# A change to a kernel

A Trainium2 kernel in raw Bass. Each change is traced through the code before it is run; then its result is given, and at the end why.

## The inputs

From the reference program:

~~~python
kernel_name = 'mk_sandwich_d1_jaxref_r4_185ccd'
_drawn_inputs = setup_inputs
def setup_inputs(seed: int=0):
    np.random.seed(seed)
    _w = jnp.asarray
    def _L0_attn_setup():
        import jax, jax.numpy as jnp
        import numpy as np
        EMBED = 1024
        HEADS = 16
        HEAD_DIM = EMBED // HEADS
        ROT = 64
        B, S = (1, 512)
        MASK_VAL = -1000000000.0
        def _rotate_every_two(x):
            r = jnp.stack((x[..., 1::2], x[..., ::2]), axis=-1)
            return r.reshape(x.shape)
        def _fixed_pos_embedding(seq_len, rot_dim):
            inv_freq = 1.0 / 10000.0 ** (jnp.arange(0, rot_dim, 2, dtype=jnp.float32) / rot_dim)
            t = jnp.arange(seq_len, dtype=jnp.float32)
            sinusoid = jnp.einsum('i,j->ij', t, inv_freq)
            return (jnp.sin(sinusoid), jnp.cos(sinusoid))
        def _apply_rotary(x, sin, cos):
            sin = jnp.repeat(sin[None, :, None, :], 2, axis=3)
            cos = jnp.repeat(cos[None, :, None, :], 2, axis=3)
            return x * cos + _rotate_every_two(x) * sin
        key = jax.random.key(seed)
        ks = jax.random.split(key, 5)
        sc = 0.02
        return {'hidden_states': jax.random.normal(ks[0], (B, S, EMBED), jnp.float32), 'Wq': jax.random.normal(ks[1], (EMBED, EMBED), jnp.float32) * sc, 'Wk': jax.random.normal(ks[2], (EMBED, EMBED), jnp.float32) * sc, 'Wv': jax.random.normal(ks[3], (EMBED, EMBED), jnp.float32) * sc, 'Wo': jax.random.normal(ks[4], (EMBED, EMBED), jnp.float32) * sc}
    _L0_attn_in = _L0_attn_setup()
    def _L0_ffn_setup():
        import jax, jax.numpy as jnp
        import numpy as np
        ALPHA = 32
        R = 16
        SCALING = ALPHA / R
        key = jax.random.key(seed)
        k1, k2, k3, k4 = jax.random.split(key, 4)
        B_, S, D = (4, 512, 1024)
        H, r, O = (8, R, 1024)
        x = jax.random.normal(k1, (B_, S, D), dtype=jnp.float32)
        A = jax.random.normal(k2, (H, r, D), dtype=jnp.float32) * 0.02
        Bm = jax.random.normal(k3, (H, O, r), dtype=jnp.float32) * 0.02
        Wr = jax.random.normal(k4, (H, D), dtype=jnp.float32) * 0.02
        br = jnp.zeros((H,), dtype=jnp.float32)
        return {'x': x, 'A': A, 'B': Bm, 'Wr': Wr, 'br': br}
    _L0_ffn_in = _L0_ffn_setup()
    _d = {'L0_attn_hidden_states': _L0_attn_in['hidden_states'], 'L0_attn_Wq': _L0_attn_in['Wq'], 'L0_attn_Wk': _L0_attn_in['Wk'], 'L0_attn_Wv': _L0_attn_in['Wv'], 'L0_attn_Wo': _L0_attn_in['Wo'], 'L0_ffn_A': _L0_ffn_in['A'], 'L0_ffn_B': _L0_ffn_in['B'], 'L0_ffn_Wr': _L0_ffn_in['Wr'], 'L0_ffn_br': _L0_ffn_in['br']}
    _x0 = _d['L0_attn_hidden_states']
    _d['L0_attn_hidden_states'] = jax.random.normal(jax.random.fold_in(jax.random.key(seed), 1), (4, 512, 1024), dtype=_x0.dtype)
    del _x0
    return _d
def setup_inputs(seed=0):
    import zlib
    import numpy as np
    out = dict(_drawn_inputs(seed))
    spreads = {'L0_ffn_br': (0.0, 0.1)}
    factors = {}
    for name, (base, spread) in spreads.items():
        noise = np.random.default_rng([zlib.crc32(name.encode()), seed]).standard_normal(out[name].shape)
        drawn = base * np.exp(spread * noise) if base else spread * noise
        out[name] = jnp.asarray(drawn.astype(out[name].dtype))
    for name, factor in factors.items():
        out[name] = (out[name] * factor).astype(out[name].dtype)
    return out
~~~

## The kernel

This version passes the check below. Parts that the changes do not touch are left out, as marked.

~~~python
from contextlib import ExitStack
import concourse.bass as bass
from concourse import mybir
F32 = mybir.dt.float32
F32R = mybir.dt.float32r
ALU = mybir.AluOpType
ACT = mybir.ActivationFunctionType
AX = mybir.AxisListType
P = 128
EMBED = 1024
SEQ = 512
BATCHES = 4
# ... lines 13 to 15 left out
KC = EMBED // P
PAIRS = HEADS // 2
# ... lines 18 to 20 left out
UNITS = PAIRS * BATCHES
# ... lines 22 to 24 left out
TILES = TOKENS // P
EXPERTS = 8
RANK = 16
HR = EXPERTS * RANK
LOGITS = EXPERTS
WLT = 384
LN_STEPS = 4
ARW = HR + LOGITS
# ... lines 33 to 49 left out
def sandwich_kernel(nc, x, wqkv, wo, ar, bt, br, cos, sin, scratch, out):
    with ExitStack() as ctx:
        def sb(stack, name, shape, dt=F32):
            return stack.enter_context(nc.sbuf_tensor(name, shape, dt))
        def sem(name):
            return ctx.enter_context(nc.semaphore(name))
        bank = [ctx.enter_context(nc.psum_tensor(f"bank{i}", [P, 512], F32)) for i in range(8)]
        grp_ps = bank[0:2]
        sc_ps = bank[2:4]
        pt_ps = bank[4:6]
        o_ps = bank[6]
# ... lines 61 to 67 stand in the diff
        big_lo = sb(ctx, "big_lo", [P, 8192], F32R)
        xT_hi = big_hi[:, :].rearrange("p (b c t) -> p b c t", b=2, c=KC)
        xT_lo = big_lo[:, :].rearrange("p (b c t) -> p b c t", b=2, c=KC)
        w_raw = sb(ctx, "w_raw", [P, 3, EMBED])
# ... lines 72 to 86 left out
        ident = sb(ctx, "ident", [P, P])
        stats = sb(ctx, "stats", [P, 2, 6])
        mv = sb(ctx, "mv", [P, 2])
        hv = sb(ctx, "hv", [P, 1])
        lnv = sb(ctx, "lnv", [P, 1])
        r0 = sb(ctx, "r0", [P, 1])
# ... lines 93 to 98 stand in the diff
        q_hl = sb(sB, "q_hl", [P, 2, 2, SEQ], F32R)
        k_hh = sb(sB, "k_hh", [P, 2, 2, SEQ], F32R)
        k_lo = sb(sB, "k_lo", [P, 2, 2, SEQ], F32R)
        w_sum = sb(sB, "w_sum", [P, EMBED])
# ... lines 103 to 116 left out
        hold_hi = xin[:, 1, :].rearrange("p (c t) -> p c t", c=KC)
        hold_lo = xn[:, 1, :].rearrange("p (c t) -> p c t", c=KC)
# ... lines 119 to 126 stand in the diff
        x1 = sb(sC, "x1", [P, 2, EMBED])
        x1_last = sb(sC, "x1_last", [P, EMBED])
        ar_raw = sb(sC, "ar_raw", [P, KC, ARW])
        br_sb = sb(sC, "br_sb", [P, ARW])
        ar_hl = sb(sC, "ar_hl", [P, KC, 2 * ARW], F32R)
        ar_hi = ar_hl[:, :, 0:ARW]
# ... lines 133 to 138 stand in the diff
        lexp = sb(sC, "lexp", [P, LOGITS])
        lsum = sb(sC, "lsum", [P, 1])
        linv = sb(sC, "linv", [P, 1])
        score = sb(sC, "score", [P, LOGITS])
        wlow = sb(sC, "wlow", [P, HR])
        wlT_hi = sb(sC, "wlT_hi", [P, P], F32R)
        wlT_lo = sb(sC, "wlT_lo", [P, P], F32R)
        res = sb(sC, "res", [P, 2, EMBED])
# ... lines 147 to 152 left out
        ln_stat = sem("ln_stat")
        ln_dve = sem("ln_dve")
        ln_act = sem("ln_act")
        normed = sem("normed")
# ... lines 157 to 160 left out
        v_hi_done = sem("v_hi_done")
        v_lo_done = sem("v_lo_done")
# ... lines 163 to 188 left out
        ffn_in = sem("ffn_in")
# ... lines 190 to 195 left out
        xres_in = [sem(f"xres_in{i}") for i in range(2)]
# ... lines 197 to 203 stand in the diff
        low_done = sem("low_done")
        soft_dve = sem("soft_dve")
        br_zeroed = sem("br_zeroed")
        soft_exp = sem("soft_exp")
        wlow_done = sem("wlow_done")
        wlt_done = sem("wlt_done")
        wlT_hi_done = sem("wlT_hi_done")
# ... lines 211 to 221 stand in the diff
        last_add = sem("last_add")
        out_out = [sem(f"out_out{i}") for i in range(2)]
# ... lines 224 to 226 left out
        def late(count, first):
            return not isinstance(count, int) or count >= first
# ... lines 229 to 246 left out
        def ahead_tile(u):
            return u + EARLY - 2
# ... lines 249 to 273 left out
        def final(t):
            return isinstance(t, int) and t == TILES - 1
# ... lines 276 to 282 stand in the diff
            return not isinstance(t, int) or 0 <= t < TILES
        def ln_first(t):
            return TILES + 3 * t - 1 if late(t, 2) else TILES + 2 * t
        def ln_second(t):
# ... lines 287 to 298 stand in the diff
                if not isinstance(n, int) or n >= EARLY:
                    sp.wait_ge(normed, n)
                elif n >= 4:
                    sp.wait_ge(normed, n - 3)
                dst, loaded, _ = x_buffer(n)
                sp.dma_start(dst, x[bass.ds(n * P, P), :]).then_inc(loaded, 16)
# ... lines 305 to 408 left out
            for h in range(2):
                sp.wait_ge(o_out[h], 16 * UNITS)
            def turn(t, i):
# ... lines 412 to 418 stand in the diff
                    sp.wait_ge(res_done, t - 1)
                    sp.dma_start(out[bass.ds((t - 2) * P, P), :], res[:, i, :]).then_inc(out_out[i], 16)
# ... lines 421 to 424 left out
            with sp.Fori(2, TILES - 4, 2) as t:
                turn(t, 0)
# ... lines 427 to 433 stand in the diff
            pool.memset(ident[:, :], 0.0).then_inc(consts, 1)
            pool.memset(mask[:, :], 0.0).then_inc(consts, 1)
            pool.wait_ge(consts, 2)
            pool.affine_select(out=ident[:, :], in_=ident[:, :], compare_op=ALU.not_equal, fill=1.0,
                               base=0, pattern=[[-1, P]], channel_multiplier=1).then_inc(consts, 1)
            diag = mask[:, SEQ - P:SEQ]
            pool.affine_select(out=diag, in_=diag, compare_op=ALU.is_ge, fill=MASKED,
                               base=0, pattern=[[-1, P]], channel_multiplier=1).then_inc(consts, 1)
# ... lines 442 to 492 left out
            def oT_low(t, i):
                pool.wait_ge(oT_hi_done, t + 1)
                pool.tensor_tensor(oT_lo[:, i, :, :], oT[:, i, :, :], oT_hi[:, i, :, :].bitcast(F32), ALU.subtract
# ... lines 496 to 508 stand in the diff
                turn(t, 0)
# ... lines 510 to 520 stand in the diff
                act.wait_ge(ln_dve, LN_STEPS * n + 1)
# ... lines 522 to 530 stand in the diff
                act.wait_ge(ln_dve, LN_STEPS * (n + 1))
                if isinstance(n, int) and 2 <= n < EARLY:
                    act.wait_ge(tr_done, x_fill((n - 2) // 4, 2 * ((n - 2) % 4) + 1) + 1)
                normal(xn[:, n % 2 if isinstance(n, int) and n < EARLY else 0, :], x_buffer(n)[0]).then_inc(normed, 1)
            def x_chunk(batch, c):
                act.wait_ge(tr_done, x_fill(batch, c) + 1)
                dst = xT_hi[:, batch % 2, 4 * (c % 2):4 * (c % 2) + 4, P * (c // 2):P * (c // 2) + P]
# ... lines 538 to 608 left out
            def slot(pair, b, half, ahead=False):
# ... lines 610 to 615 left out
                for s in range(STEPS):
# ... lines 617 to 652 left out
                    if isinstance(u, int) and u == UNITS + 1:
                        if s == 1:
                            oT_high(2, 0, 32)
# ... lines 656 to 679 stand in the diff
            def oT_high(t, i, count):
                act.wait_ge(oT_in[i], count)
                if late(t, 2):
                    act.wait_ge(y_done, t - 1)
                act.activation(oT_hi[:, i, :, :], oT[:, i, :, :], ACT.Copy).then_inc(oT_hi_done, 1)
# ... lines 685 to 709 left out
            def x2T_high(t, k):
                act.wait_ge(x2t_done, 2 * t + k + 1)
                if late(t, 1) and k == 0:
                    act.wait_ge(low_done, t)
                act.activation(x2T_hi[:, 4 * k:4 * k + 4, :], x2_bank(t, k)[:, :].rearrange("p (c t) -> p c t", c=4),
                               ACT.Copy).then_inc(x2T_hi_done, 1)
# ... lines 716 to 730 stand in the diff
                act.activation(lexp[:, :], low[:, HR:ARW], ACT.Exp, bias=lmax[:, 0:1],
                               accum_out=lsum[:, 0:1]).then_inc(soft_exp, 1)
            def wlT_high(t):
                act.wait_ge(wlt_done, t + 1)
                if late(t, 1):
# ... lines 736 to 754 stand in the diff
                turn(t, 0)
                turn(t + 1, 1)
# ... lines 757 to 778 stand in the diff
            mixture(before, 0)
            ln_start(ln_third(last))
            mixture(last, 1)
            act.wait_ge(last_shift, 1)
            act.dma_start(out[last * P:TILES * P, half(1)], res[:, 1, half(1)]).then_inc(out_out[1], 16)
        @block.vector
        def _(dve):
# ... lines 786 to 815 stand in the diff
                ln_stats([tile[:, 0:512], tile[:, 512:1024]])
            def x_half(n, k):
                tile, loaded, count = x_buffer(n)
                dve.wait_ge(loaded, count)
                dve.bn_stats(stats[:, k, :], tile[:, 512 * k:512 * k + 512]).then_inc(ln_stat, 1)
# ... lines 821 to 885 left out
            def o_add(a, h):
# ... lines 887 to 889 left out
                dve.tensor_tensor(o_sum[:, h, :], o_ps[0:DH, :], o_low[:, :], ALU.add).then_inc(osum_done, 1)
            def first_slot():
# ... lines 892 to 901 stand in the diff
# ... lines 902 to 905 left out
            def slot(pair, b, half, ahead=False):
# ... lines 907 to 910 left out
                for s in range(STEPS):
# ... lines 912 to 933 left out
                    if real(u):
                        if s in (4, 5):
                            q_low(u, b, s - 4)
# ... lines 937 to 943 stand in the diff
                        if s == 1:
# ... lines 945 to 964 stand in the diff
                ln_variance(ln_first(t))
# ... lines 966 to 968 left out
            dve.tensor_reduce(sign[:, :], ident[:, 1:P:2], AX.X, ALU.add).then_inc(rope_set, 1)
            dve.wait_ge(rope_set, 1)
            dve.tensor_scalar(sign[:, :], sign[:, :], -2.0, 1.0, ALU.mult, ALU.add).then_inc(rope_set, 1)
            def next_variance(n):
                dve.wait_ge(ln_dve, LN_STEPS * n)
# ... lines 974 to 990 stand in the diff
            x_chunk(0, 4)
            x_half(4, 1)
# ... lines 993 to 1003 stand in the diff
                                     op0=ALU.mult, op1=ALU.add).then_inc(rope_set, 1)
            run_slots(dve, slot)
            def e_stats(t):
# ... lines 1007 to 1021 stand in the diff
                m = 5 * t
                dve.wait_ge(soft_exp, t + 1)
                dve.reciprocal(linv[:, :], lsum[:, :]).then_inc(soft_dve, 1)
                dve.wait_ge(soft_dve, m + 4)
                dve.tensor_scalar(score[:, :], lexp[:, :], linv[:, 0:1], SCORE_SCALE, ALU.mult, ALU.mult
                                  ).then_inc(soft_dve, 1)
                dve.wait_ge(soft_dve, m + 5)
                if late(t, 1):
                    dve.wait_ge(wlt_done, t)
                dve.tensor_tensor(wlow[:, :].rearrange("p (h r) -> p h r", h=EXPERTS),
                                  low[:, 0:HR].rearrange("p (h r) -> p h r", h=EXPERTS),
                                  score[:, :].rearrange("p (h o) -> p h o", o=1).to_broadcast([P, EXPERTS, RANK]),
                                  ALU.mult).then_inc(wlow_done, 1)
            def wlT_low(t):
# ... lines 1036 to 1071 stand in the diff
                turn(t, 0)
                turn(t + 1, 1)
# ... lines 1074 to 1118 stand in the diff
        def _(pe):
            def products(dst, terms, first, last):
                for n, (lhsT, rhs) in enumerate(terms):
# ... lines 1122 to 1226 left out
            def y_half(t, i, k, c0, c1):
                if k == 0 and c0 == 0 and c1 > c0:
                    if isinstance(t, int) and t == 0:
                        pe.wait_ge(rot_done, 2 * UNITS)
                    pe.wait_ge(oT_hi_done, t + 1)
                    pe.wait_ge(oT_lo_done, t + 1)
# ... lines 1233 to 1239 stand in the diff
                    pe.wait_ge(neg_done, STEPS * UNITS)
                for c in range(c0, c1):
                    if isinstance(t, int) and t == 0 and k == 0:
                        pe.wait_ge(wo_hi_done, c + 1)
                        pe.wait_ge(wo_lo_done, c + 1)
                    cols = slice(512 * k, 512 * k + 512)
                    last = products(y_ps[i][k][:, :], [(oT_hi[:, i, c, :], wo_hi[c][:, cols]),
                                                       (oT_lo[:, i, c, :], wo_hi[c][:, cols]),
# ... lines 1248 to 1255 stand in the diff
                for s in range(STEPS):
# ... lines 1257 to 1285 left out
            for n, count in enumerate((6, 7, 4, 0)):
                x_chunk(0, 2 * n)
                x_chunk(0, 2 * n + 1)
# ... lines 1289 to 1315 stand in the diff
                    if c % 4 == 0:
                        pe.wait_ge(x2T_hi_done, 2 * t + c // 4 + 1)
                        pe.wait_ge(x2T_lo_done, 2 * t + c // 4 + 1)
                    pe.matmul(o_ps[:, 0:2 * ARW], x2T_hi[:, c, :], ar_hl[:, c, :], start=c == 0, stop=False)
                    last = pe.matmul(o_ps[:, 0:ARW], x2T_lo[:, c, :], ar_hi[:, c, :], start=False, stop=c == KC - 1)
                last.then_inc(low_done, 1)
            def experts_half(t, k):
                if k == 0:
                    pe.wait_ge(wlT_hi_done, t + 1)
                    pe.wait_ge(wlT_lo_done, t + 1)
# ... lines 1326 to 1334 stand in the diff
                if k == 1:
                    last.then_inc(e_done, 1)
                elif final(t):
                    last.then_inc(last_e, 1)
                elif isinstance(t, int) and t == TILES - 2:
                    last.then_inc(before_e, 1)
            def experts(t):
                experts_half(t, 0)
                experts_half(t, 1)
            def low_turn(t):
                pe.wait_ge(wlow_done, t + 1)
                pe.transpose(o_ps[:, WLT:WLT + P], wlow[:, :], ident[:, :]).then_inc(wlt_done, 1)
            def keep_warm(count):
# ... lines 1348 to 1368 stand in the diff
                turn(t, 0)
                turn(t + 1, 1)
# ... lines 1371 to 1388 stand in the diff
def kernel(L0_attn_hidden_states, L0_attn_Wq, L0_attn_Wk, L0_attn_Wv, L0_attn_Wo, L0_ffn_A, L0_ffn_B, L0_ffn_Wr,
# ... lines 1390 to 1421 left out
~~~

## The check

Each version is built for the chip and then run in the instruction-level simulator with its race detector on. The run must end, and the outputs must be finite and agree with the reference within bounds. A version can fail by a data race, a semaphore race, a deadlock, NaN or inf, wrong values, a read of memory that it has not written, or a refusal by the build. The simulator fills memory that was never written with NaN and refuses most reads of bytes that still belong to an earlier tile.

## Change 1, to the kernel above

~~~diff
--- before.py
+++ after.py
@@ -61,7 +61,7 @@
         tr_ps = bank[7]
         y_ps = [grp_ps, sc_ps]
         sL = ExitStack()
-        spare = sb(sL, "spare", [P, 8192])
+        sb(sL, "below", [P, 8192])
         land = sb(sL, "land", [P, 8192])
         sL.close()
         big_hi = sb(ctx, "big_hi", [P, 8192], F32R)
@@ -93,6 +93,11 @@
         rr = sb(ctx, "rr", [P, 1])
         rstd = sb(ctx, "rstd", [P, 1])
         nmr = sb(ctx, "nmr", [P, 1])
+        rs1 = sb(ctx, "rs1", [P, 1])
+        nm1 = sb(ctx, "nm1", [P, 2])
+        rs2 = sb(ctx, "rs2", [P, 1])
+        nm2 = sb(ctx, "nm2", [P, 1])
+        nm3 = sb(ctx, "nm3", [P, 1])
         rstd_last = sb(ctx, "rstd_last", [P, 1])
         nmr_last = sb(ctx, "nmr_last", [P, 1])
         sB = ExitStack()
@@ -119,8 +124,6 @@
         sB.close()
         sC = ExitStack()
         xres = land[:, EMBED * (KC - 2):EMBED * KC].rearrange("p (i n) -> p i n", i=2)
-        z = spare[:, EMBED * (KC - 2):EMBED * (KC - 1)]
-        xn2 = spare[:, EMBED * (KC - 1):EMBED * KC]
         bt_raw = w_raw[:, 2, :]
         bt_hi = w_hi[:, 2, :]
         bt_lo = w_lo[:, 2, :]
@@ -133,6 +136,10 @@
         ar_lo = ar_hl[:, :, ARW:2 * ARW]
         x2T_hi = sb(sC, "x2T_hi", [P, KC, P], F32R)
         x2T_lo = sb(sC, "x2T_lo", [P, KC, P], F32R)
+        ones = sb(sC, "ones", [P, P])
+        ar_sum = sb(sC, "ar_sum", [P, ARW])
+        col_sum = sb(sC, "col_sum", [P, ARW])
+        base = sb(sC, "base", [P, ARW])
         low_lo = sb(sC, "low_lo", [P, ARW])
         low = sb(sC, "low", [P, ARW])
         lmax = sb(sC, "lmax", [P, 1])
@@ -197,7 +204,13 @@
         oT_hi_done = sem("oT_hi_done")
         oT_lo_done = sem("oT_lo_done")
         y_done = sem("y_done")
+        x1_half = sem("x1_half")
         x1_done = sem("x1_done")
+        ar_sum_done = sem("ar_sum_done")
+        col_done = sem("col_done")
+        col_read = sem("col_read")
+        base_done = sem("base_done")
+        shifted = sem("shifted")
         x2t_done = sem("x2t_done")
         x2T_hi_done = sem("x2T_hi_done")
         x2T_lo_done = sem("x2T_lo_done")
@@ -211,11 +224,11 @@
         wlT_lo_done = sem("wlT_lo_done")
         e_done = sem("e_done")
         res_done = sem("res_done")
-        last_y = sem("last_y")
-        last_z = sem("last_z")
+        y0_done = sem("y0_done")
         last_sum = sem("last_sum")
         last_shift = sem("last_shift")
-        last_xn = sem("last_xn")
+        before_norm = sem("before_norm")
+        before_add = sem("before_add")
         last_e = sem("last_e")
         before_e = sem("before_e")
         last_res = sem("last_res")
@@ -276,7 +289,11 @@
         def half(k):
             return slice(512 * k, 512 * k + 512)
         def x2_bank(t, k):
-            return grp_ps[0] if isinstance(t, int) and t >= TILES - 2 and k == 1 else tr_ps
+            return grp_ps[0] if final(t) and k == 1 else tr_ps
+        def x1_of(t, i):
+            return x1_last if final(t) else x1[:, i, :]
+        def mixed_by(t):
+            return TILES + t + 1
         def e_bank(t, k):
             return sc_ps[k] if final(t) else pt_ps[k]
         def tiled(t):
@@ -287,12 +304,6 @@
             return ln_first(t) + 1
         def ln_third(t):
             return 4 * TILES - 1 if isinstance(t, int) and t == TILES - 1 else TILES + 3 * t + 4
-        def of_last(n):
-            return isinstance(n, int) and n in (ln_first(TILES - 1), ln_second(TILES - 1), ln_third(TILES - 1))
-        def normed_by(n):
-            if isinstance(n, int) and n == ln_third(TILES - 3):
-                return ln_first(TILES - 1) + 1
-            return ln_first(TILES - 1) if isinstance(n, int) and n == ln_first(TILES - 1) else n + 1
         @block.sync
         def _(sp):
             def load_x(n):
@@ -412,7 +423,12 @@
                 more = tiled(t + 2) and not (isinstance(t, int) and t >= TILES - 2)
                 if more and late(t, 2):
                     load_oT(t + 2, i)
-                if final(t - 2):
+                if isinstance(t, int) and t == TILES:
+                    sp.wait_ge(before_add, 1)
+                    sp.dma_start(out[(t - 2) * P:(t - 1) * P, half(0)], res[:, i, half(0)]).then_inc(out_out[i], 16)
+                    sp.wait_ge(res_done, t - 1)
+                    sp.dma_start(out[(t - 2) * P:(t - 1) * P, half(1)], res[:, i, half(1)]).then_inc(out_out[i], 16)
+                elif final(t - 2):
                     sp.wait_ge(last_add, 1)
                     sp.dma_start(out[(TILES - 1) * P:TILES * P, half(0)], res[:, i, half(0)]).then_inc(out_out[i], 16)
                 elif tiled(t - 2):
@@ -427,7 +443,7 @@
                 turn(t + 1, 1)
             for t in range(TILES - 4, TILES + 2):
                 turn(t, t % 2)
-            sp.wait_ge(out_out[0], 16 * TILES // 2)
+            sp.wait_ge(out_out[0], 16 * TILES // 2 + 16)
             sp.wait_ge(out_out[1], 16 * TILES // 2 + 16)
         @block.gpsimd
         def _(pool):
@@ -496,13 +512,12 @@
                                    ).then_inc(oT_lo_done, 1)
             run_slots(pool, slot)
             def mixed(t, i):
-                pool.wait_ge(normed, normed_by(ln_third(t)))
+                pool.wait_ge(normed, mixed_by(t))
                 pool.tensor_tensor(res[:, i, :], res[:, i, :], x1[:, i, :], ALU.add).then_inc(res_done, 1)
             def turn(t, i):
-                if late(t, 3):
-                    mixed(t - 3, 1 - i)
                 if not final(t):
                     oT_low(t + 1, 1 - i)
+                mixed(t - 2, i)
             for t in range(2, 6):
                 turn(t, t % 2)
             with pool.Fori(6, TILES - 2, 2) as t:
@@ -510,11 +525,10 @@
                 turn(t + 1, 1)
             for t in range(TILES - 2, TILES):
                 turn(t, t % 2)
-            pool.wait_ge(last_z, 1)
-            pool.wait_ge(xres_in[1], 16 * TILES // 2)
-            pool.tensor_tensor(x1_last[:, half(0)], z[:, half(0)], xres[:, 1, half(0)], ALU.add).then_inc(x1_done, 1)
-            mixed(TILES - 3, 1)
-            mixed(TILES - 2, 0)
+            pool.wait_ge(before_norm, 1)
+            pool.tensor_tensor(res[:, 0, half(0)], res[:, 0, half(0)], x1[:, 0, half(0)], ALU.add).then_inc(before_add, 1)
+            pool.wait_ge(normed, mixed_by(TILES - 2))
+            pool.tensor_tensor(res[:, 0, half(1)], res[:, 0, half(1)], x1[:, 0, half(1)], ALU.add).then_inc(res_done, 1)
         @block.scalar
         def _(act):
             def ln_start(n):
@@ -522,9 +536,6 @@
                 act.activation(lnv[:, :], hv[:, :], ACT.Ln, scale=-2.0).then_inc(ln_act, 1)
                 act.wait_ge(ln_act, 2 * n + 1)
                 act.activation(r0[:, :], lnv[:, :], ACT.Exp, scale=-0.5).then_inc(ln_act, 1)
-            def ln_rstd(n):
-                ln_start(n)
-                act.wait_ge(ln_dve, LN_STEPS * n + LN_STEPS)
             def normal(dst, src, of_tile=(nmr, rstd)):
                 return act.activation(dst, src, ACT.Identity, bias=of_tile[0][:, 0:1], scale=of_tile[1][:, 0:1])
             def x_normal(n):
@@ -656,24 +667,15 @@
                         if s == 2:
                             ln_start(ln_first(0))
                         if s == 3:
-                            y_normal(0, 0)
                             act.wait_ge(ffn_in, 32)
                             act.activation(ar_hi, ar_raw[:, :, :], ACT.Copy).then_inc(ffn_hi_done, 1)
                             o_lower(u - 2, 1)
                         if s == 4:
                             ln_start(ln_second(0))
-                            x1_normal(0, 0)
                     if isinstance(u, int) and u == UNITS and s == 5:
                         act.wait_ge(bt_in, 16)
                         act.wait_ge(grp_done, 3 * UNITS)
                         act.activation(bt_hi, bt_raw, ACT.Copy).then_inc(bt_hi_done, 1)
-            def y_normal(t, i):
-                act.wait_ge(ln_dve, LN_STEPS * (ln_first(t) + 1))
-                normal(z[:, half(0)], y_ps[i][0][:, :])
-                normal(z[:, half(1)], y_ps[i][1][:, :]).then_inc(normed, 1)
-            def x1_normal(t, i):
-                act.wait_ge(ln_dve, LN_STEPS * (ln_second(t) + 1))
-                normal(xn2, x1[:, i, :]).then_inc(normed, 1)
             def wo_high(c):
                 act.wait_ge(wo_in[c], 16)
                 act.activation(wo_hi[c], wo_raw[c], ACT.Copy).then_inc(wo_hi_done, 1)
@@ -716,15 +718,17 @@
             def shift(dst):
                 return act.activation(dst, dst, ACT.Identity, bias=nmr_last[:, 0:1], scale=1.0)
             def mixture(t, i):
-                act.wait_ge(ln_dve, LN_STEPS * (ln_third(t) + 1))
+                act.wait_ge(shifted, t + 1)
                 if late(t, 2):
                     act.wait_ge(out_out[i], 8 * (t - i))
                 if final(t):
                     normal(res[:, i, half(0)], e_bank(t, 0)[:, :], (nmr_last, rstd_last)).then_inc(last_res, 1)
-                    act.wait_ge(last_sum, 2)
+                    act.wait_ge(last_sum, 1)
                     shift(res[:, i, half(1)]).then_inc(last_shift, 1)
                 else:
-                    normal(res[:, i, half(0)], e_bank(t, 0)[:, :])
+                    first = normal(res[:, i, half(0)], e_bank(t, 0)[:, :])
+                    if isinstance(t, int) and t == TILES - 2:
+                        first.then_inc(before_norm, 1)
                     normal(res[:, i, half(1)], e_bank(t, 1)[:, :]).then_inc(normed, 1)
             def logits_exp(t):
                 act.wait_ge(soft_dve, 5 * t + 3)
@@ -736,19 +740,18 @@
                     act.wait_ge(e_done, t)
                 act.activation(wlT_hi[:, :], o_ps[:, WLT:WLT + P], ACT.Copy).then_inc(wlT_hi_done, 1)
             def turn(t, i):
-                x2T_high(t - 2, 0)
-                if late(t, 3):
-                    mixture(t - 3, 1 - i)
-                x2T_high(t - 2, 1)
                 ln_start(ln_first(t - 1))
                 if not final(t):
                     oT_high(t + 1, 1 - i, 8 * (t + i) + 16)
-                y_normal(t - 1, 1 - i)
                 logits_exp(t - 2)
+                ln_start(ln_second(t - 1))
                 wlT_high(t - 2)
-                ln_start(ln_second(t - 1))
-                x1_normal(t - 1, 1 - i)
+                x2T_high(t - 1, 0)
                 ln_start(ln_third(t - 2))
+                x2T_high(t - 1, 1)
+                mixture(t - 2, i)
+            x2T_high(0, 0)
+            x2T_high(0, 1)
             for t in range(2, 6):
                 turn(t, t % 2)
             with act.Fori(6, TILES - 2, 2) as t:
@@ -757,22 +760,12 @@
             for t in range(TILES - 2, TILES):
                 turn(t, t % 2)
             last, before = TILES - 1, TILES - 2
-            x2T_high(before, 0)
             ln_start(ln_first(last))
-            x2T_high(before, 1)
-            act.wait_ge(ln_dve, LN_STEPS * (ln_first(last) + 1))
-            normal(z[:, half(0)], y_ps[1][0][:, :], (nmr_last, rstd_last)).then_inc(last_z, 1)
-            act.wait_ge(last_sum, 1)
-            shift(x1_last[:, half(1)]).then_inc(normed, 1)
-            mixture(TILES - 3, 1)
+            x2T_high(last, 0)
+            logits_exp(before)
+            x2T_high(last, 1)
             ln_start(ln_second(last))
-            logits_exp(before)
-            act.wait_ge(ln_dve, LN_STEPS * (ln_second(last) + 1))
-            normal(xn2[:, half(0)], x1_last[:, half(0)], (nmr_last, rstd_last)).then_inc(last_xn, 1)
-            normal(xn2[:, half(1)], x1_last[:, half(1)], (nmr_last, rstd_last)).then_inc(normed, 1)
             wlT_high(before)
-            x2T_high(last, 0)
-            x2T_high(last, 1)
             logits_exp(last)
             wlT_high(last)
             ln_start(ln_third(before))
@@ -786,30 +779,24 @@
             def ln_stats(src):
                 dve.bn_stats(stats[:, 0, :], src[0]).then_inc(ln_stat, 1)
                 dve.bn_stats(stats[:, 1, :], src[1]).then_inc(ln_stat, 1)
-            def layernorm(n, src):
-                ln_stats(src)
-                ln_variance(n)
-                ln_scale(n)
             def ln_variance(n):
                 dve.wait_ge(ln_stat, 3 * n + 2)
                 dve.sem_inc(gate_dve, 1)
                 dve.bn_aggr(mv[:, :], stats[:, :, :].rearrange("p a b -> p (a b)")).then_inc(ln_stat, 1)
                 dve.wait_ge(ln_stat, 3 * n + 3)
                 dve.tensor_scalar(hv[:, :], mv[:, 1:2], EPS, -0.5, ALU.add, ALU.mult).then_inc(ln_dve, 1)
-            def ln_scale(n):
+            def ln_scale(n, over=rstd, shift=nmr, read_by=None):
                 dve.wait_ge(ln_act, 2 * n + 2)
                 dve.wait_ge(ln_dve, LN_STEPS * n + 1)
                 dve.tensor_scalar(rr[:, :], r0[:, :], hv[:, 0:1], r0[:, 0:1], ALU.mult, ALU.mult).then_inc(ln_dve, 1)
-                over, shift = (rstd_last, nmr_last) if of_last(n) else (rstd, nmr)
-                if of_last(n):
-                    if n > ln_first(TILES - 1):
-                        dve.wait_ge(normed, normed_by(ln_first(TILES - 1) if n == ln_second(TILES - 1) else ln_second(TILES - 1)))
-                elif late(n, 1):
-                    dve.wait_ge(normed, normed_by(ln_third(TILES - 3)) if isinstance(n, int) and n == ln_third(TILES - 2) else n)
+                if read_by is not None:
+                    dve.wait_ge(normed, read_by)
                 dve.wait_ge(ln_dve, LN_STEPS * n + 2)
                 dve.tensor_scalar(over[:, :], rr[:, :], 1.5, r0[:, 0:1], ALU.add, ALU.mult).then_inc(ln_dve, 1)
                 dve.wait_ge(ln_dve, LN_STEPS * n + 3)
-                dve.tensor_scalar(shift[:, :], mv[:, 0:1], over[:, 0:1], -1.0, ALU.mult, ALU.mult).then_inc(ln_dve, 1)
+                dve.tensor_scalar(shift[:, 0:1], mv[:, 0:1], over[:, 0:1], -1.0, ALU.mult, ALU.mult).then_inc(ln_dve, 1)
+            def x_scale(n):
+                ln_scale(n, rstd, nmr, n if late(n, 1) else None)
             def x_stats(n):
                 tile, loaded, count = x_buffer(n)
                 dve.wait_ge(loaded, count)
@@ -892,10 +879,10 @@
                 x_half(6, 1)
                 ln_variance(6)
                 rotate(0, 0, 0)
-                ln_scale(6)
+                x_scale(6)
                 x_variance(7)
                 x_chunk(1, 0)
-                ln_scale(7)
+                x_scale(7)
                 x_chunk(1, 1)
                 q_low(0, 0, 0)
                 q_low(0, 0, 1)
@@ -937,7 +924,7 @@
                         if s == 7 and not leads:
                             k_low(u, b, 0)
                     if prepares(u, ahead) and s == 6:
-                        ln_scale(ahead_tile(u) + 1)
+                        x_scale(ahead_tile(u) + 1)
                     if ahead and s in HOLD_AT:
                         hold_chunk(u, HOLD_AT.index(s), half, ahead)
                     if isinstance(u, int) and u == UNITS + 1:
@@ -945,20 +932,40 @@
                             y_variance(0, 0)
                         if s == 3:
                             dve.memset(br_sb[:, 0:HR], 0.0).then_inc(br_zeroed, 1)
-                            ln_scale(ln_first(0))
-                            x1_sum(0, 0)
-                            dve.wait_ge(x1_done, 1)
-                            layernorm(ln_second(0), [x1[:, 0, 0:512], x1[:, 0, 512:1024]])
+                            dve.memset(ones[:, :], 1.0).then_inc(ar_sum_done, 1)
+                            y_scale(0, 0)
+                            x1_halves(0, 0)
+                            x1_stats(0, 0, 0)
+                            x1_stats(0, 0, 1)
+                            ln_variance(ln_second(0))
                             o_add(u - 2, 1)
+                            x1_scale(0)
                             dve.wait_ge(ffn_hi_done, 1)
                             dve.tensor_tensor(ar_lo, ar_raw[:, :, :], ar_hi.bitcast(F32), ALU.subtract
                                               ).then_inc(ffn_lo_done, 1)
-            def x1_sum(t, i):
-                dve.wait_ge(normed, normed_by(ln_first(t)))
+                            dve.tensor_reduce(ar_sum[:, :], ar_raw[:, :, :].rearrange("p c n -> p n c"), AX.X, ALU.add
+                                              ).then_inc(ar_sum_done, 1)
+            def half_stats(k, src):
+                dve.bn_stats(stats[:, k, :], src).then_inc(ln_stat, 1)
+            def y_scale(t, i):
+                ln_scale(ln_first(t), rs1, nm1[:, i:i + 1])
+            def x1_halves(t, i):
+                dve.wait_ge(ln_dve, LN_STEPS * (ln_first(t) + 1))
                 dve.wait_ge(xres_in[i], 8 * (t - i) + 16)
-                if late(t, 2):
+                if late(t, 2) and not final(t):
                     dve.wait_ge(res_done, t - 1)
-                dve.tensor_tensor(x1[:, i, :], z, xres[:, i, :], ALU.add).then_inc(x1_done, 1)
+                for k, read in enumerate((x1_half, x1_done)):
+                    dve.scalar_tensor_tensor(out=x1_of(t, i)[:, half(k)], in0=y_ps[i][k][:, :], scalar=rs1[:, 0:1],
+                                             in1=xres[:, i, half(k)], op0=ALU.mult, op1=ALU.add).then_inc(read, 1)
+            def x1_stats(t, i, k):
+                dve.wait_ge((x1_half, x1_done)[k], t + 1)
+                half_stats(k, x1_of(t, i)[:, half(k)])
+            def x1_scale(t):
+                ln_scale(ln_second(t), rs2, nm2)
+            def low_base(t):
+                dve.wait_ge(ln_dve, LN_STEPS * (ln_second(t) + 1))
+                dve.scalar_tensor_tensor(out=base[:, :], in0=col_sum[:, :], scalar=nm2[:, 0:1], in1=br_sb[:, :],
+                                         op0=ALU.mult, op1=ALU.add).then_inc(base_done, 1)
             def y_variance(t, i):
                 dve.wait_ge(y_done, t + 1)
                 ln_stats([y[:, :] for y in y_ps[i]])
@@ -974,17 +981,17 @@
                 ln_variance(n)
             x_variance(0)
             x_stats(1)
-            ln_scale(0)
+            x_scale(0)
             next_variance(1)
-            ln_scale(1)
+            x_scale(1)
             x_stats(2)
             next_variance(2)
             x_stats(3)
-            ln_scale(2)
+            x_scale(2)
             next_variance(3)
             x_chunk(0, 0)
             x_chunk(0, 1)
-            ln_scale(3)
+            x_scale(3)
             x_chunk(0, 2)
             x_chunk(0, 3)
             x_half(4, 0)
@@ -993,11 +1000,11 @@
             next_variance(4)
             for c in range(5, CHUNKS):
                 x_chunk(0, c)
-            ln_scale(4)
+            x_scale(4)
             x_stats(5)
             next_variance(5)
             x_half(6, 0)
-            ln_scale(5)
+            x_scale(5)
             dve.wait_ge(tables_in, 32)
             dve.wait_ge(rope_set, 2)
             dve.scalar_tensor_tensor(out=rope[:, :], in0=raw[:, :], scalar=sign[:, 0:1], in1=rope[:, :],
@@ -1007,15 +1014,20 @@
                 dve.wait_ge(e_done, t + 1)
                 ln_stats([e_bank(t, k)[:, :] for k in range(2)])
                 ln_variance(ln_third(t))
+            def e_scale(t, i):
+                over, bias = (rstd_last, nmr_last) if final(t) else (rstd, nmr)
+                ln_scale(ln_third(t), over, nm3, None if final(t) else mixed_by(t - 1))
+                dve.wait_ge(ln_dve, LN_STEPS * (ln_third(t) + 1))
+                dve.tensor_tensor(bias[:, :], nm3[:, :], nm1[:, i:i + 1], ALU.add).then_inc(shifted, 1)
             def low_sum(t):
                 m = 5 * t
                 dve.wait_ge(low_done, t + 1)
-                if isinstance(t, int) and t == 0:
-                    dve.wait_ge(br_zeroed, 1)
-                    dve.wait_ge(ffn_in, 32)
-                dve.tensor_tensor(low_lo[:, :], o_ps[:, ARW:2 * ARW], br_sb[:, :], ALU.add).then_inc(soft_dve, 1)
+                dve.wait_ge(base_done, t + 1)
+                dve.scalar_tensor_tensor(out=low_lo[:, :], in0=o_ps[:, ARW:2 * ARW], scalar=rs2[:, 0:1], in1=base[:, :],
+                                         op0=ALU.mult, op1=ALU.add).then_inc(soft_dve, 1)
                 dve.wait_ge(soft_dve, m + 1)
-                dve.tensor_tensor(low[:, :], o_ps[:, 0:ARW], low_lo[:, :], ALU.add).then_inc(soft_dve, 1)
+                dve.scalar_tensor_tensor(out=low[:, :], in0=o_ps[:, 0:ARW], scalar=rs2[:, 0:1], in1=low_lo[:, :],
+                                         op0=ALU.mult, op1=ALU.add).then_inc(soft_dve, 1)
                 dve.wait_ge(soft_dve, m + 2)
                 dve.tensor_reduce(lmax[:, :], low[:, HR:ARW], AX.X, ALU.max, negate=True).then_inc(soft_dve, 1)
             def weigh(t):
@@ -1036,36 +1048,40 @@
                 dve.wait_ge(wlT_hi_done, t + 1)
                 dve.tensor_tensor(wlT_lo[:, :], o_ps[:, WLT:WLT + P], wlT_hi[:, :].bitcast(F32), ALU.subtract
                                   ).then_inc(wlT_lo_done, 1)
-            def scaled_sum(dst, bank_k, src, n, over):
-                dve.wait_ge(ln_dve, LN_STEPS * (n + 1))
-                dve.scalar_tensor_tensor(out=dst, in0=bank_k[:, :], scalar=over[:, 0:1], in1=src,
-                                         op0=ALU.mult, op1=ALU.add).then_inc(last_sum, 1)
             def x2T_low(t, k):
                 dve.wait_ge(x2T_hi_done, 2 * t + k + 1)
                 dve.tensor_tensor(x2T_lo[:, 4 * k:4 * k + 4, :], x2_bank(t, k)[:, :].rearrange("p (c t) -> p c t", c=4),
                                   x2T_hi[:, 4 * k:4 * k + 4, :].bitcast(F32), ALU.subtract).then_inc(x2T_lo_done, 1)
-            def half_stats(k, src):
-                dve.bn_stats(stats[:, k, :], src).then_inc(ln_stat, 1)
             def turn(t, i):
                 dve.wait_ge(y_done, t)
-                half_stats(0, y_ps[1 - i][0][:, :])
-                if late(t, 3):
-                    ln_scale(ln_third(t - 3))
-                x2T_low(t - 2, 0)
                 half_stats(1, y_ps[1 - i][1][:, :])
                 ln_variance(ln_first(t - 1))
-                x2T_low(t - 2, 1)
-                ln_scale(ln_first(t - 1))
+                y_scale(t - 1, 1 - i)
+                x1_halves(t - 1, 1 - i)
                 low_sum(t - 2)
-                x1_sum(t - 1, 1 - i)
+                x1_stats(t - 1, 1 - i, 0)
                 weigh(t - 2)
-                dve.wait_ge(x1_done, t)
-                half_stats(0, x1[:, 1 - i, half(0)])
-                half_stats(1, x1[:, 1 - i, half(1)])
+                x1_stats(t - 1, 1 - i, 1)
+                ln_variance(ln_second(t - 1))
+                x1_scale(t - 1)
+                low_base(t - 1)
                 wlT_low(t - 2)
-                ln_variance(ln_second(t - 1))
-                ln_scale(ln_second(t - 1))
                 e_stats(t - 2)
+                x2T_low(t - 1, 0)
+                e_scale(t - 2, i)
+                x2T_low(t - 1, 1)
+                dve.wait_ge(y0_done, t)
+                half_stats(0, y_ps[i][0][:, :])
+            dve.wait_ge(col_done, 1)
+            dve.tensor_copy(col_sum[:, :], tr_ps[:, 0:ARW]).then_inc(col_read, 1)
+            dve.wait_ge(ffn_in, 32)
+            dve.wait_ge(br_zeroed, 1)
+            dve.wait_ge(col_read, 1)
+            low_base(0)
+            x2T_low(0, 0)
+            x2T_low(0, 1)
+            dve.wait_ge(y0_done, 1)
+            half_stats(0, y_ps[1][0][:, :])
             for t in range(2, 6):
                 turn(t, t % 2)
             with dve.Fori(6, TILES - 2, 2) as t:
@@ -1074,45 +1090,39 @@
             for t in range(TILES - 2, TILES):
                 turn(t, t % 2)
             last, before = TILES - 1, TILES - 2
-            dve.wait_ge(last_y, 1)
-            half_stats(0, y_ps[1][0][:, :])
-            ln_scale(ln_third(TILES - 3))
             dve.wait_ge(y_done, TILES)
             half_stats(1, y_ps[1][1][:, :])
             ln_variance(ln_first(last))
-            x2T_low(before, 0)
-            ln_scale(ln_first(last))
-            dve.wait_ge(xres_in[1], 16 * TILES // 2)
-            scaled_sum(x1_last[:, half(1)], y_ps[1][1], xres[:, 1, half(1)], ln_first(last), rstd_last)
-            x2T_low(before, 1)
-            dve.wait_ge(normed, normed_by(ln_first(last)))
-            half_stats(1, x1_last[:, half(1)])
-            dve.wait_ge(x1_done, TILES)
-            half_stats(0, x1_last[:, half(0)])
+            y_scale(last, 1)
+            x1_halves(last, 1)
+            low_sum(before)
+            x1_stats(last, 1, 0)
+            x2T_low(last, 0)
+            x1_stats(last, 1, 1)
             ln_variance(ln_second(last))
-            low_sum(before)
-            ln_scale(ln_second(last))
+            x2T_low(last, 1)
+            x1_scale(last)
+            low_base(last)
             weigh(before)
+            low_sum(last)
             wlT_low(before)
-            x2T_low(last, 0)
-            x2T_low(last, 1)
+            weigh(last)
             dve.wait_ge(before_e, 1)
             half_stats(0, e_bank(before, 0)[:, :])
-            low_sum(last)
+            wlT_low(last)
             dve.wait_ge(e_done, before + 1)
             half_stats(1, e_bank(before, 1)[:, :])
-            weigh(last)
             ln_variance(ln_third(before))
-            wlT_low(last)
-            ln_scale(ln_third(before))
+            e_scale(before, 0)
             dve.wait_ge(last_e, 1)
             half_stats(0, e_bank(last, 0)[:, :])
             dve.wait_ge(e_done, TILES)
             half_stats(1, e_bank(last, 1)[:, :])
             ln_variance(ln_third(last))
-            ln_scale(ln_third(last))
+            e_scale(last, 1)
             dve.wait_ge(out_out[1], 8 * (last - 1))
-            scaled_sum(res[:, 1, half(1)], e_bank(last, 1), x1_last[:, half(1)], ln_third(last), rstd_last)
+            dve.scalar_tensor_tensor(out=res[:, 1, half(1)], in0=e_bank(last, 1)[:, :], scalar=rstd_last[:, 0:1],
+                                     in1=x1_last[:, half(1)], op0=ALU.mult, op1=ALU.add).then_inc(last_sum, 1)
             dve.wait_ge(last_res, 1)
             dve.tensor_tensor(res[:, 1, half(0)], res[:, 1, half(0)], x1_last[:, half(0)], ALU.add).then_inc(last_add, 1)
         @block.tensor
@@ -1233,7 +1243,7 @@
                     if isinstance(t, int) and t == 1:
                         pe.wait_ge(neg_done, STEPS * UNITS - 1)
                     if late(t, 2):
-                        pe.wait_ge(normed, normed_by(ln_first(t - 2)))
+                        pe.wait_ge(x1_done, t - 1)
                 if isinstance(t, int) and t == 0 and k == 1 and c0 == 0:
                     pe.wait_ge(v_read, UNITS)
                 if isinstance(t, int) and t == 1 and k == 1 and c0 == 0:
@@ -1248,8 +1258,8 @@
                                                        (oT_hi[:, i, c, :], wo_lo[c][:, cols])], c == 0, c == KC - 1)
                 if k == 1 and c1 == KC:
                     last.then_inc(y_done, 1)
-                elif final(t) and c1 == KC:
-                    last.then_inc(last_y, 1)
+                elif k == 0 and c1 == KC and late(t, 1):
+                    last.then_inc(y0_done, 1)
             def slot(pair, b, half, ahead=False):
                 u = 2 * pair + b + UPH * half
                 n = pair + PAIRS * half
@@ -1289,27 +1299,30 @@
                 warm(count)
             project(0, 0, 0, 0, 0, GROUP_MM, True)
             run_slots(pe, slot)
-            def x2_turn(t, k):
-                if k == 0 and final(t):
-                    pe.wait_ge(last_xn, 1)
-                elif k == 0 or final(t):
-                    pe.wait_ge(normed, normed_by(ln_second(t)))
-                if isinstance(t, int) and t >= TILES - 2:
-                    turned = 2 * t - 1 if t == TILES - 1 and k == 0 else 2 * t
-                    pe.wait_ge(x2T_hi_done, turned)
-                    pe.wait_ge(x2T_lo_done, turned)
-                elif late(2 * t + k, 1):
+            def x2_turn(t, i, k):
+                pe.wait_ge((x1_half, x1_done)[k], t + 1)
+                if isinstance(t, int) and t == 0 and k == 0:
+                    pe.wait_ge(col_read, 1)
+                elif not (final(t) and k == 1):
                     pe.wait_ge(x2T_hi_done, 2 * t + k)
                     pe.wait_ge(x2T_lo_done, 2 * t + k)
+                src = x1_of(t, i)
                 for c in range(4):
-                    last = pe.transpose(x2_bank(t, k)[:, P * c:P * c + P], xn2[:, P * (4 * k + c):P * (4 * k + c) + P],
+                    last = pe.transpose(x2_bank(t, k)[:, P * c:P * c + P], src[:, P * (4 * k + c):P * (4 * k + c) + P],
                                         ident[:, :])
                 last.then_inc(x2t_done, 1)
+            def columns():
+                pe.wait_ge(ar_sum_done, 2)
+                pe.wait_ge(v_hi_done, UNITS)
+                pe.wait_ge(v_lo_done, UNITS)
+                pe.matmul(tr_ps[:, 0:ARW], ones[:, :], ar_sum[:, :], start=True, stop=True).then_inc(col_done, 1)
             def low_rank(t):
                 if isinstance(t, int) and t == 0:
                     pe.wait_ge(ffn_lo_done, 1)
                     pe.wait_ge(osum_done, HEADS * BATCHES)
-                if late(t, 1):
+                if final(t):
+                    pe.wait_ge(soft_dve, 5 * t - 3)
+                elif late(t, 1):
                     pe.wait_ge(wlT_hi_done, t)
                     pe.wait_ge(wlT_lo_done, t)
                 for c in range(KC):
@@ -1326,9 +1339,9 @@
                     if isinstance(t, int) and t == 0:
                         pe.wait_ge(bt_lo_done, 1)
                     if final(t):
-                        pe.wait_ge(normed, normed_by(ln_first(t)))
+                        pe.wait_ge(x1_done, TILES)
                     elif late(t, 1):
-                        pe.wait_ge(normed, normed_by(ln_third(t - 1)))
+                        pe.wait_ge(normed, mixed_by(t - 1))
                 cols = slice(512 * k, 512 * k + 512)
                 last = products(e_bank(t, k)[:, :], [(wlT_hi[:, :], bt_hi[:, cols]), (wlT_lo[:, :], bt_hi[:, cols]),
                                                      (wlT_hi[:, :], bt_lo[:, cols])], True, True)
@@ -1348,21 +1361,25 @@
                 for _ in range(count):
                     pe.matmul(grp_ps[1][:, :], wo_hi[0][:, 0:P], wo_hi[0][:, 0:512], start=True, stop=True)
             def turn(t, i):
-                first = 1 if isinstance(t, int) and t == 2 else 0
-                turned, mixed = (2, 4) if final(t) else (3, 5)
-                y_half(t, i, 0, 0, first)
-                x2_turn(t - 2, 0)
-                y_half(t, i, 0, first, 3)
-                x2_turn(t - 2, 1)
-                y_half(t, i, 0, 3, 6)
+                y_half(t, i, 0, 0, 1)
                 low_rank(t - 2)
-                y_half(t, i, 0, 6, KC)
-                y_half(t, i, 1, 0, turned)
+                y_half(t, i, 0, 1, 7)
                 low_turn(t - 2)
-                y_half(t, i, 1, turned, mixed)
+                y_half(t, i, 0, 7, KC)
+                y_half(t, i, 1, 0, 1)
                 experts(t - 2)
-                y_half(t, i, 1, mixed, KC)
-            y_half(1, 1, 1, 0, KC)
+                y_half(t, i, 1, 1, 2)
+                x2_turn(t - 1, 1 - i, 0)
+                y_half(t, i, 1, 2, 3)
+                x2_turn(t - 1, 1 - i, 1)
+                y_half(t, i, 1, 3, KC)
+            y_half(1, 1, 1, 0, 3)
+            columns()
+            y_half(1, 1, 1, 3, 5)
+            x2_turn(0, 0, 0)
+            y_half(1, 1, 1, 5, 6)
+            x2_turn(0, 0, 1)
+            y_half(1, 1, 1, 6, KC)
             for t in range(2, 6):
                 turn(t, t % 2)
             with pe.Fori(6, TILES - 2, 2) as t:
@@ -1371,18 +1388,15 @@
             for t in range(TILES - 2, TILES):
                 turn(t, t % 2)
             last, before = TILES - 1, TILES - 2
-            x2_turn(before, 0)
-            x2_turn(before, 1)
-            keep_warm(7)
             low_rank(before)
-            keep_warm(12)
+            keep_warm(6)
+            x2_turn(last, 1, 0)
+            x2_turn(last, 1, 1)
+            keep_warm(5)
+            low_rank(last)
             low_turn(before)
-            x2_turn(last, 0)
-            x2_turn(last, 1)
-            experts_half(before, 0)
-            low_rank(last)
-            experts_half(before, 1)
-            keep_warm(6)
+            keep_warm(3)
+            experts(before)
             low_turn(last)
             keep_warm(3)
             experts(last)
~~~

### Trace

1. Hunks in diff order:
- `spare` becomes an unnamed `below`; `z` and `xn2` go.
- New [P,1]/[P,2] tiles: `rs1`, `nm1`, `rs2`, `nm2`, `nm3`. New sC tiles: `ones`, `ar_sum`, `col_sum`, `base`.
- New semaphores: `x1_half`, `ar_sum_done`, `col_done`, `col_read`, `base_done`, `shifted`, `y0_done`, `before_norm`, `before_add`.
- `x2_bank` uses `grp_ps[0]` only for the final tile's k=1; `x1_of` and `mixed_by` are added; `normed_by` goes.
- SP sends tile 14 in halves. Pool loses its x1 sum and adds tile 14 in halves.
- ACT loses the y and x1 normals; `mixture` waits on `shifted`.
- DVE forms unshifted x1 from PSUM, folds layer norm 2 into `low_sum`, and gets a new turn and tail.
- PE transposes x1 directly, adds `columns()`, and has a new turn and tail; final `low_rank` waits on `soft_dve`.

2. Is the algebra kept? 2048 tokens give TILES = 16. Stored x1 is `rs1*y + xres`, lacking the per-token `nm1`. Its variance is unaffected by that shift, and `rs2*x1 + nm2` is the same normalized row. `low = rs2*(x1@ar) + nm2*col_sum + br` follows. `columns()` multiplies all-ones by `ar_sum`, already reduced over c, so every partition gets the full column sum. The residual needs `nm1` back: `bias = nm3 + nm1[:, i:i+1]` feeds mixture. Values close.

3. Layer-norm numbering. Turn t uses first(t-1), second(t-1), third(t-2): turn 2 is 18, 19, 20; turn 3 is 21, 22, 23; turn 15 is 57, 58, 59. The tail is 60, 61, 62, 63. ACT issues `ln_start` in the same order. Each number makes two bn_stats and one aggr increment on `ln_stat`, and the early `half_stats(0, y_ps[i][0])` comes after third's aggregate. `3*n+2` holds.

4. `normed`. There are 16 x tiles, then one increment per non-final mixture, so mixture t brings it to 17+t, which equals `mixed_by(t)`. For t=0, `mixed_by(-1)` = 16, satisfied by the x tiles. Pool's tile 14 waits for 31, correct.

5. Output counts. `res_done` gets 14 increments from `mixed(0..13)` and one for tile 14. SP turn 16 waits `t - 1` = 15. `out_out[0]` gets 7*16 + 32 = 144 = `16 * TILES // 2 + 16`. `out_out[1]` likewise is 144 with ACT's DMA. Mixture 14 waits 112, seven stores, before either half of tile 14 can issue. Closed.

6. Turn-level deadlock? At turn 6, `y_half(6)` waits `x1_done` 5, from DVE turn 5. `low_rank(4)` needs x2T of tile 4 from turn 5. `low_turn(4)` needs DVE `weigh(4)`, which needs ACT `logits_exp(4)`. ACT had only `ln_start(first(5))` and `oT_high` before that, the latter with `y_done` 6 from PE turn 5. `experts(4)` then needs both wlT halves and `mixed_by(3)` from turn 5. `x2_turn(5, k)` follows, and ACT's `x2T_high` and third `ln_start` alternate with DVE's `x2T_low` and `e_scale` without a cycle. `y0_done` at turn 6 needs tiles 1..6, and the `7, KC` call precedes every later block. No cycle.

7. Reuse of x1 and y banks. `x1_halves(14)` waits `res_done` 13, set by `mixed(12)`, the last reader of slot 0. y banks are rewritten after `x1_done` t-1, following both DVE reads. The final experts write `sc_ps` after `x1_done` 16. Final `x2_turn` k=1 writes `grp_ps[0]`, last read for tile 14, whose `x1_done` 15 was awaited in turn 15. `keep_warm` on `grp_ps[1]` is covered by the same wait.

8. Startup. `columns()` waits `ar_sum_done` 2, covering the memset and the reduce. `x2_turn(0,0,0)` waits `col_read`, after the copy from `tr_ps`. `ones` and `ar_sum` live in sC, over sB storage; lines 103 to 116 are omitted, so the overlaid sB tile cannot be named. The earlier users of `tr_ps` are likewise omitted. Each new `scalar_tensor_tensor` has at most one PSUM tensor, legal for VectorE. The new tiles come to about 2 KiB and the total cannot be formed.

9. The tail's `o_ps` bank. Ordinary `low_rank(t)` waits `wlT_hi_done` t and `wlT_lo_done` t, although it writes columns 0:272 while wlT uses 384:512. That keeps the whole bank to one user. For t=15 the wait is now `soft_dve` 72. Each tile adds five; tile 14 starts at 70, so 72 is its second sum. This protects the old low values, but permits `low_rank(15)` before `low_turn(14)`.

10. What orders `low_turn(14)` against `low_sum(15)`? PE issues `low_rank(last)`, then `low_turn(before)`, which waits only `wlow_done` 15 and writes `o_ps[:, 384:512]`. DVE runs `weigh(before)`, then `low_sum(last)`, which waits `low_done` 16 and `base_done` 16 and reads `o_ps[:, 136:272]`, then `o_ps[:, 0:136]`. `low_done` 16 fires on `low_rank`'s last matmul, before the transpose. `base_done` 16 is DVE's own. No `wlt_done` wait stands before `low_sum(last)`; the one in `weigh(last)` is later. No wait makes the transpose follow that read either.

11. Can it overlap in practice? If `low_rank(15)` finishes first, completion of `weigh(14)` releases PE's transpose and lets DVE enter `low_sum(15)` together. If `weigh(14)` finishes first, `low_done` 16 releases DVE while PE goes straight to the transpose. Both orders aim the two accesses at about the same moment.

12. Do disjoint columns save it? The Trainium skill's PSUM page states that a TensorE write and a VectorE read of one bank and quadrant collide even at disjoint columns, and that colliding readers mostly get wrong data. Both span all partitions of bank 6. ACT's `wlT_high(before)` also reads `o_ps` after `wlt_done` 15, with nothing ordering it against `low_sum(last)`; the same page counts read against read.

13. Remaining tail. `low_turn(15)` follows `experts(14)`, which awaited both wlT halves of tile 14. `wlT_high(15)` waits `e_done` 15 before overwriting the weights. `rstd_last` and `nmr_last` are used only for tile 15 and are read after `shifted` 16. These close.

14. Counts, algebra and turn order hold. The fault met first is the unordered pair on bank 6: PE's `low_turn(before)` transpose against DVE's `low_sum(last)` read. The forecast is a PSUM bank conflict reported as a data race. The doubt is whether the detector works by bank or by bytes; by bytes, columns 0:272 and 384:512 would not meet.

Verdict before the run: it fails with a data race (chance of passing: 40 in 100).

### Result

The version failed with a data race.

~~~text
PsumBankConflict: PSUM bank conflict (core 0): PE WRITE(bank6) and the earlier DVE READ(bank6) both use PSUM bank 6, partitions 0-31, and nothing orders them: the earlier instruction is DVE instruction #2051 and engine PE is only synchronized with DVE instructions through #2050.
Prior Instruction I-6426 : DVE TensorScalarPtr wait:S[base_done]>=16 out=[dt.float32@low_lo_set:[[136, 128], [1, 136]]] in=[dt.float32@bank6_set+136:[[512, 128], [1, 136]], dt.float32@rs2_set:[[1, 128], [1, 1]], dt.float32@base_set:[[136, 128], [1, 136]]] op0=AluOpType.mult reverse0=False op1=AluOpType.add reverse1=False apply_transpose=False is_tensor_scalar_addr=False is_scalar_tensor_tensor=True is_tensor_tensor_scan=False negate_second_output=False  update:S[soft_dve]++1
Current Instruction I-10982 :  PE Matmult wait:S[wlow_done]>=15 out=[dt.float32@bank6_set+384:[[512, 128], [1, 128]]] in=[dt.float32@ident_set:[[128, 128], [1, 128]], dt.float32@wlow_set:[[128, 128], [1, 128]]] start_tensor_calc=True stop_tensor_calc=True is_transpose=True tile_size=(128, 128) tile_position=(0, 0)  update:S[wlt_done]++1
~~~

## Trying a fix

Steps 10 to 12 found this. The prior read is `low_sum(last)`'s first sum (`base_done` 16, bank 6 columns 136:272); the current write is `low_turn(before)`'s transpose (`wlow_done` 15, columns 384:512). PE must also await both sums, `soft_dve` 77, which orders ACT's `wlT_high(before)` read behind them too.

~~~diff
--- before.py
+++ after.py
@@ -1395,4 +1395,5 @@
             keep_warm(5)
             low_rank(last)
+            pe.wait_ge(soft_dve, 5 * last + 2)
             low_turn(before)
             keep_warm(3)
~~~

Tile 15 starts at 75 on `soft_dve`; its two reads of `o_ps` bring 76 and 77, so the transpose and, through `wlt_done` 15, both wlT copies follow them. No cycle arises: `low_sum(last)` needs `low_rank(last)`, already issued, and `weigh(before)`, while the `wlt_done` wait is later in `weigh(last)`. The space total does not change. The risk left is a later fault in the reordered tail or in code left out. Chance of passing: 85 in 100.

The patched version passed the check.

The run confirms that the wait at `soft_dve` 77 orders the transpose after both reads and that the printed program then passes; the patched version was not run on a chip. The patch cures the fault and keeps the change, but gives up any overlap of tile 14's transpose with the two sums of `low_sum(last)`. "PE must also await both sums" is too strong: `low_turn(before)` ahead of a `low_rank(last)` that awaits `wlT_hi_done` and `wlT_lo_done` 15 would order them too, provided that DVE's `wlT_low(before)` also moves ahead of `low_sum(last)`. In the printed DVE order that alternative would deadlock: `low_sum(last)` waits for `low_done` 16, and the `wlT_lo_done` 15 that `low_rank(last)` would await comes only after it.

## Why change 1 failed

Before the change, the tail had `low_turn(before)` ahead of `low_rank(last)`, which also waited for `wlT_hi_done` and `wlT_lo_done` 15, so bank 6 was handed over whole.

The deciding rule is in the message and the Trainium skill's PSUM page: one bank and quadrant must not be used by two engines at once, even at disjoint columns. On a chip an overlap raises `PSUM_COLLISION` and mostly gives the reader wrong data; not run.

The trace in hindsight. The forecast of the trace was right. Steps 9 to 12 decided it. Step 13 is false where it says `rstd_last` and `nmr_last` "are read after `shifted` 16": DVE's last `scalar_tensor_tensor` reads `rstd_last` behind `ln_dve` 256 (4 * 64) with no `shifted` wait; that read is still ordered. Step 10 is too broad in saying that no `wlt_done` wait stands before `low_sum(last)`: `weigh(before)` waits `wlt_done` 14 there; what is missing is a wait for 15, so its conclusion stands. The other printed counts recompute, among them 72, 144, 31 and layer norms 60 to 63. The result settles step 14's doubt: columns 136:272 and 384:512 conflict by bank. The message does not name step 12's second suspicion, ACT's `wlT_high(before)` against `low_sum(last)`; in the patched version `wlt_done` 15 comes after both reads, so that pair is ordered as well. Step 8 rested partly on left-out lines about overlays and earlier `tr_ps` users.

To carry over. When a tail is reordered so that the next tile's matmuls enter a PSUM bank before the previous tile's transpose into it, check that waits order that transpose against the next tile's reads by other engines in the same bank and quadrant, even at disjoint columns.
